# A change to a kernel

A Trainium2 kernel in raw Bass for eight cores. Each change is traced through the code before it is run; then its result is given, and at the end why.

## The inputs

The reference program's inputs, by name, type and shape, before any split over the cores:

~~~text
L0_attn_x: float32 [16, 256, 128]
L0_attn_in_proj_w: float32 [512, 128]
L0_attn_conv_w: float32 [256, 1, 4]
L0_attn_conv_b: float32 [256]
L0_attn_x_proj_w: float32 [40, 256]
L0_attn_dt_proj_w: float32 [256, 8]
L0_attn_dt_proj_b: float32 [256]
L0_attn_A_log: float32 [256, 16]
L0_attn_D: float32 [256]
L0_attn_out_proj_w: float32 [128, 256]
L0_attn_ln1_g: float32 [128]
L0_attn_ln1_b: float32 [128]
L0_attn_ln2_g: float32 [128]
L0_attn_ln2_b: float32 [128]
L0_attn_ffn_w1: float32 [512, 128]
L0_attn_ffn_b1: float32 [512]
L0_attn_ffn_w2: float32 [128, 512]
L0_attn_ffn_b2: float32 [128]
L0_ffn_Wg: float32 [8, 128, 512]
L0_ffn_Wu: float32 [8, 128, 512]
L0_ffn_Wd: float32 [8, 512, 128]
~~~

## The kernel

This version passes the check below. Parts that the changes do not touch are left out, as marked.

~~~python
from contextlib import ExitStack
import concourse.bass as bass
from concourse import mybir
F32 = mybir.dt.float32
F32R = mybir.dt.float32r
ALU = mybir.AluOpType
ACT = mybir.ActivationFunctionType
CORES = 8
P = 128
EPS = 1e-5
DMA = 16
TAPS = 4
NS = 16
PACK = {}
_at = 0
for _name, _n in (("g1", 1), ("b1", 1), ("g2", 1), ("b2", 1), ("conv_b", 2),
                  ("dt_b", 2), ("D", 2), ("ffn_b1", 4), ("A_log", 32)):
    PACK[_name] = (_at, _at + _n)
    _at += _n
PACKED = _at
PE_AT = {"sum_quad 0": 3.5, "sum_quad 1": 5.86, "sum_quad 2": 8.5, "sum_quad 3": 10.39, "out_proj": 11.14,
         "turn_h": 12.78, "ffn1 0": 13.001, "ffn1 1": 13.05, "ffn2 0": 13.13, "ffn1 2": 13.252,
         "ffn2 1": 13.253, "ffn1 3": 13.253, "ffn2 2": 13.752, "ffn2 3": 13.86,
         "turn_x": 15.2, "turn_y": 18.22}
DVE_AT = {"scan 0": -4.22, "read 0": -4.11, "scan 1": -3.11, "read 1": -2.11, "scan 2": -1.12, "scan 3": -0.7,
          "scan 4": -0.65, "read 2": -0.16, "read 3": 0.53, "read 4": 0.59, "scan 5": 1.19, "add_quad 0": 1.64,
          "scan 6": 1.74, "read 5": 1.74, "scan 7": 1.84, "read 6": 2.64, "scan 8": 2.74, "read 7": 2.95,
          "scan 9": 3.44, "scan 10": 3.63, "read 8": 3.64, "add_quad 1": 3.64, "read 9": 4.24, "read 10": 4.44,
          "scan 11": 4.84, "scan 12": 5.43, "read 11": 6.42, "scan 13": 6.52, "scan 14": 6.63, "read 12": 6.67,
          "add_quad 2": 6.73, "scan 15": 7.04, "read 13": 7.05, "read 14": 7.14, "read 15": 8.99,
          "add_quad 3": 8.991, "gate": 9.64, "norm2": 10.03, "norm2_end": 11.311, "norm3": 13.56,
          "norm3_end": 13.561, "split_x": 14.42, "norm4": 18.92, "norm4_end": 19.67}
ACT_AT = {"split_hi 5": 2.5, "split_hi 6": 3, "split_down 0": 8.36, "split_down 1": 9, "split_hi 7": 9.39,
          "split_down 2": 10, "split_down 3": 11.25, "split_down 4": 11.25, "turned_h": 12.25, "relu 0": 12.35,
          "relu 1": 12.59, "relu 2": 12.98, "relu 3": 13.001, "split_down 5": 13.5, "split_down 6": 14.25,
          "split_down 7": 14.5, "high_x": 14.78, "take_sum": 17.14}
POOL_AT = {"rsqrt 1 0": -0.89, "rsqrt 2 0": 4.11, "first 0": 5.5, "second 0": 7.25, "first 1": 9.11,
           "second 1": 11, "first 2": 14.5, "second 2": 15.74, "split_lo 5": 15.74, "first 3": 15.74,
           "split_lo 6": 15.74, "split_lo 7": 15.74, "split_down 0": 15.741, "residuals": 15.742,
           "rsqrt 1 1": 15.743, "split_down 1": 15.75, "split_down 2": 15.753, "split_down 3": 15.9,
           "split_down 4": 15.91, "rsqrt 2 1": 15.99, "split_down 5": 15.99, "split_down 6": 15.99,
           "split_down 7": 15.99}
def placed(table, start, end):
    for key in sorted((k for k, at in table.items() if start <= at < end), key=table.get):
        name, *numbers = key.split()
        yield name, [int(n) for n in numbers]
def build(nc, x, packed, conv_rows, win, xproj, dtproj, wout, w1, w2, ffn_b2, wg, wu, wd, bc_dram, out):
    NCH, L, DM = x.shape
    NE, _, FF = wg.shape
    NJ = L // P
    DI = win.shape[1] // 2
    NT = DI // P
    WIDE = NT * L
    FT = FF // P
    PAIRS = NE * FT // 2
    FFT = w1.shape[1] // P
    BC = 2 * NS
    XP = xproj.shape[1]
    LO = 64
    DA_RING, W_RING, H_RING, HC_RING, STAGE_RING, B_RING, C_RING = 14, 6, 3, 4, 3, 4, 4
    NQ = NS // 2
    NR = NS // 4
    TOTAL = NCH * NS
    SPLITS = range(PAIRS - 2, NCH * PAIRS - 2)
    assert DM == P and NT == 2 and NCH == 2 and NJ == 2 and WIDE == 512
    with ExitStack() as ctx:
        def sb(name, shape, dt=F32):
            return ctx.enter_context(nc.sbuf_tensor(name, shape, dt))
        def bank(name):
            return ctx.enter_context(nc.psum_tensor(name, [P, 512], F32))
        def sem(name):
            return ctx.enter_context(nc.semaphore(name))
        par = sb("par", [P, PACKED])
        a_neg = sb("a_neg", [P, NT, NS])
        win_sb = sb("win_sb", [P, 2 * DI])
        wconv = sb("wconv", [P, TAPS, DI])
        xproj_sb = sb("xproj_sb", [P, NT, XP])
        dtw = sb("dtw", [XP, DI])
        dtw_hi = sb("dtw_hi", [XP, DI], F32R)
        dtw_lo = sb("dtw_lo", [XP, DI], F32R)
        wout_sb = sb("wout_sb", [P, NT, DM])
        w1_sb = sb("w1_sb", [P, FFT * P])
        w2_sb = sb("w2_sb", [P, FFT, DM])
        b2_rows = sb("b2_rows", [P, DM])
        w_stage = sb("w_stage", [P, STAGE_RING, 2, FF])
        w_hi = sb("w_hi", [P, NE, 2, FF], F32R)
        w_lo = sb("w_lo", [P, NE, 2, FF], F32R)
        w_down = sb("w_down", [P, NE, FF])
        ident = sb("ident", [P, P])
        ident_r = sb("ident_r", [P, P], F32R)
        diag_d = sb("diag_d", [P, NT, P])
        idle = sb("idle", [P, 256], mybir.dt.bfloat16)
        pick = sb("pick", [XP, BC])
        pick_r = sb("pick_r", [XP, BC], F32R)
        minus_half = sb("minus_half", [P, NJ])
        xf = sb("xf", [P, NCH, NJ, DM])
        xb = sb("xb", [P, NCH, NJ, DM])
        xn = sb("xn", [P, NCH, NJ, DM])
        xnT = sb("xnT", [P, NCH, TAPS - 1 + L])
        xc = sb("xc", [P, NCH, WIDE])
        sz = sb("sz", [P, NCH, WIDE])
        bc = sb("bc", [XP, NCH, L], F32R)
        dt = sb("dt", [P, NCH, WIDE])
        u = sb("u", [P, NCH, WIDE])
        bc_raw = dtw[0:BC, :]
        b_rep = sb("b_rep", [P, B_RING, 2 * L])
        c_rep = sb("c_rep", [P, C_RING, 2 * L])
        with ExitStack() as scans_only:
            dA = scans_only.enter_context(nc.sbuf_tensor("dA", [P, DA_RING, NT, L], F32))
            w = scans_only.enter_context(nc.sbuf_tensor("w", [P, W_RING, WIDE], F32))
        wd_hi = sb("wd_hi", [P, NE, FF], F32R)
        wd_lo = sb("wd_lo", [P, NE, FF], F32R)
        hm_hi = sb("hm_hi", [P, 2, 2 * L], F32R)
        hm_lo = sb("hm_lo", [P, 2, 2 * L], F32R)
        assert 2 * NE * FF + 4 * 2 * L == (DA_RING + W_RING) * WIDE
        h = sb("h", [P, H_RING, WIDE])
        hc = sb("hc", [P, HC_RING, WIDE])
        conv_sb = hc[:, 0:2, :].rearrange("p a b -> p (a b)")
        y2 = win_sb
        x1 = sb("x1", [P, L])
        xs = dt[:, :, 0:L]
        hT = sb("hT", [P, L])
        fh = wconv
        x_hi = sb("x_hi", [P, NCH, L], F32R)
        x_lo = sb("x_lo", [P, NCH, L], F32R)
        sg = sb("sg", [P, 2, 2 * L])
        hm = sb("hm", [P, 2, 2 * L])
        yT = hT
        res = xn
        stats = sb("stats", [P, 4, NCH, NJ, 6])
        mv = sb("mv", [P, 4, NCH, NJ, 2])
        ve = sb("ve", [P, 4, NCH, NJ])
        rstd = sb("rstd", [P, 4, NCH, NJ])
        ps_g = [bank("ps_g0"), bank("ps_g1")]
        ps_u = [bank("ps_u0"), bank("ps_u1")]
        ps_m = bank("ps_m")
        ps_b = bank("ps_b")
        ps_c = bank("ps_c")
        ps_y = bank("ps_y")
        ps_cs = [ps_c, ps_b]
        ps_dt = [ps_y, ps_u[0]]
        par_loaded, conv_loaded, win_loaded = sem("par_loaded"), sem("conv_loaded"), sem("win_loaded")
        xproj_loaded, dtw_loaded, tailw_loaded, b2_loaded, xb_ready = sem("xproj_loaded"), sem("dtw_loaded"), sem("tailw_loaded"), sem("b2_loaded"), sem("xb_ready")
        x_loaded = [sem(f"x_loaded{c}") for c in range(NCH)]
        stage_loaded = [sem(f"stage_loaded{r}") for r in range(STAGE_RING)]
        wd_loaded = [sem(f"wd_loaded{e}") for e in range(NE)]
        bc_stored, stored = sem("bc_stored"), sem("stored")
        b_loaded = [sem(f"b_loaded{r}") for r in range(B_RING)]
        c_loaded = [sem(f"c_loaded{r}") for r in range(C_RING)]
        zeroed, ident_made, consts_made, pick_steps = sem("zeroed"), sem("ident_made"), sem("consts_made"), sem("pick_steps")
        a_exp, a_made, diag_made = sem("a_exp"), sem("a_made"), sem("diag_made")
        wconv_made, dtw_split = sem("wconv_made"), sem("dtw_split")
        w_hi_made, w_lo_made = sem("w_hi_made"), sem("w_lo_made")
        wd_hi_made, wd_lo_made = sem("wd_hi_made"), sem("wd_lo_made")
        ln_steps = [sem(f"ln_steps{k}") for k in range(4)]
        ln_var = [sem(f"ln_var{k}") for k in range(4)]
        ln_rstd = [sem(f"ln_rstd{k}") for k in range(4)]
        ln_done = [sem(f"ln_done{k}") for k in range(4)]
        turned = [sem(f"turned{k}") for k in range(4)]
        xnT_ready, conv_done, z_done, xc_ready, sz_ready = (
            sem("xnT_ready"), sem("conv_done"), sem("z_done"), sem("xc_ready"), sem("sz_ready"))
        xproj_done, bc_hi, bc_ready, dt_done = sem("xproj_done"), sem("bc_hi"), sem("bc_ready"), sem("dt_done")
        dt_ready, u_ready = sem("dt_ready"), sem("u_ready")
        b_spread, b_copied, bc_rows, c_spread = sem("b_spread"), sem("b_copied"), sem("bc_rows"), sem("c_spread")
        w_first, dA_ready, w_ready, scanned, read_out, y_summed, dx_added, first_added, second_added, quad_added = (
            sem("w_first"), sem("dA_ready"), sem("w_ready"), sem("scanned"), sem("read_out"), sem("y_summed"), sem("dx_added"),
            sem("first_added"), [sem("second_added_pool"), sem("second_added_dve")], sem("quad_added"))
        y2_ready, out_done, x1_ready, xs_ready, hT_ready, xs1_ready = (
            sem("y2_ready"), sem("out_done"), sem("x1_ready"), sem("xs_ready"), sem("hT_ready"), sem("xs1_ready"))
        ffn1_done, fh_ready, ffn2_done, x2_ready = sem("ffn1_done"), sem("fh_ready"), sem("ffn2_done"), sem("x2_ready")
        x_hi_ready, x_lo_ready = sem("x_hi_ready"), sem("x_lo_ready")
        gates_full, ups_full, silu_ready, hm_ready, hm_hi_ready, hm_lo_ready, down_done = (
            sem("gates_full"), sem("ups_full"), sem("silu_ready"), sem("hm_ready"), sem("hm_hi_ready"),
            sem("hm_lo_ready"), sem("down_done"))
        yT_ready, res_ready = sem("yT_ready"), sem("res_ready")
        def col(name, k=0):
            return par[:, PACK[name][0] + k:PACK[name][0] + k + 1]
        def tile(t):
            return slice(t * L, (t + 1) * L)
        def blk(j):
            return slice(j * P, (j + 1) * P)
        def split_turn(e):
            return (e - SPLITS.start // 2) % NE
        def slot(c, n):
            return hc[:, (n + c * (n // 4)) % HC_RING, :]
        def since(eng, s, value):
            if value > 0:
                eng.wait_ge(s, value)
        def twice(a):
            return a.unsqueeze(1).to_broadcast([P, NT, L])
        def both(a):
            return a.rearrange("p (t l) -> p t l", t=NT)
        block = ctx.enter_context(nc.Block())
        @block.sync
        def _(sp):
            def load_expert(e):
                since(sp, w_hi_made, e - STAGE_RING + 1)
                since(sp, w_lo_made, e - STAGE_RING + 1)
                slot = w_stage[:, e % STAGE_RING, :, :]
                done = stage_loaded[e % STAGE_RING]
                sp.dma_start(slot[:, 0, :], wg[e, :, :]).then_inc(done, DMA)
                sp.dma_start(slot[:, 1, :], wu[e, :, :]).then_inc(done, DMA)
            def load_down(e):
                sp.dma_start(w_down[:, e, :].rearrange("p (k d) -> p k d", d=DM),
                             wd[e, :, :].rearrange("(k p) d -> p k d", p=P)).then_inc(wd_loaded[e], DMA)
            def store_bc(c):
                sp.wait_ge(bc_rows, c + 1)
                sp.dma_start(bc_dram[c, :, :], bc_raw[:, :]).then_inc(bc_stored, DMA)
                sp.wait_ge(bc_stored, DMA * (c + 1))
            def load_b(c, q):
                g = c * NQ + q
                since(sp, w_ready, 2 * (g - B_RING) + 1)
                sp.dma_start(b_rep[:, g % B_RING, :].rearrange("p (i l) -> p i l", i=2),
                             bc_dram[c, 2 * q:2 * q + 2, :].unsqueeze(0).to_broadcast([P, 2, L])
                             ).then_inc(b_loaded[g % B_RING], DMA)
            def load_c(q):
                since(sp, read_out, NS + 2 * (q - C_RING + 1) if q >= C_RING else 0)
                sp.dma_start(c_rep[:, q % C_RING, :].rearrange("p (i l) -> p i l", i=2),
                             bc_dram[1, NS + 2 * q:NS + 2 * q + 2, :].unsqueeze(0).to_broadcast([P, 2, L])
                             ).then_inc(c_loaded[q % C_RING], DMA)
            def store(c):
                sp.wait_ge(res_ready, c + 1)
                sp.dma_start(out[c, :, :].rearrange("(j p) d -> p j d", p=P), res[:, c, :, :]).then_inc(stored, DMA)
            for c in range(NCH):
                sp.dma_start(xf[:, c, :, :], x[c, :, :].rearrange("(j p) d -> p j d", p=P)).then_inc(x_loaded[c], DMA)
                if c == 0:
                    sp.dma_start(win_sb[:, :], win).then_inc(win_loaded, DMA)
            sp.dma_start(xproj_sb[:, :, :], xproj.rearrange("(t p) n -> p t n", p=P)).then_inc(xproj_loaded, DMA)
            sp.dma_start(dtw[:, :], dtproj).then_inc(dtw_loaded, DMA)
            for e in range(STAGE_RING):
                load_expert(e)
            store_bc(0)
            for q in range(1, B_RING):
                load_b(0, q)
            for e in range(STAGE_RING, 6):
                load_expert(e)
            sp.dma_start(wout_sb[:, :, :], wout.rearrange("(t p) n -> p t n", p=P)).then_inc(tailw_loaded, DMA)
            sp.dma_start(w1_sb[:, :], w1).then_inc(tailw_loaded, DMA)
            sp.dma_start(w2_sb[:, :, :], w2.rearrange("(k p) n -> p k n", p=P)).then_inc(tailw_loaded, DMA)
            for q in range(B_RING, NQ):
                load_b(0, q)
            for e in range(NE):
                load_down(e)
            store_bc(1)
            for q in range(NQ):
                load_b(1, q)
                load_c(q)
                if q == NQ - 3:
                    load_expert(6)
                    load_expert(7)
            for c in range(NCH):
                store(c)
            sp.wait_ge(stored, DMA * NCH)
        @block.tensor
        def _(pe):
            mm = nc.tensor.matmul
            def turn(k, c, dst, src):
                for j in range(NJ):
                    last = nc.tensor.transpose(dst[:, blk(j)], src[:, blk(j)], ident[:, :])
                last.then_inc(turned[k], 1)
            def wake(times, dst):
                pe.wait_ge(zeroed, 1)
                for _ in range(times):
                    mm(dst[:, 0:256], idle[:, 0:P], idle[:, :], start=True, stop=True)
            def turn1(c):
                pe.wait_ge(ln_done[0], c + 1)
                pe.wait_ge(ident_made, 1)
                turn(0, c, ps_g[c], xn[:, c, :, :].rearrange("p j d -> p (j d)"))
            def conv(c, t):
                if t == 0:
                    pe.wait_ge(xnT_ready, c + 1)
                since(pe, xc_ready, NT * (c - 1) + t + 1)
                for k in range(TAPS):
                    pe.wait_ge(wconv_made, k + 1)
                    last = mm(ps_u[t][:, 0:L], wconv[:, k, blk(t)], xnT[:, c, k:k + L],
                              start=(k == 0), stop=(k == TAPS - 1))
                last.then_inc(conv_done, 1)
            def z(c):
                pe.wait_ge(xnT_ready, c + 1)
                pe.wait_ge(win_loaded, DMA)
                for t in range(NT):
                    last = mm(ps_g[c][:, tile(t)], win_sb[:, DI + t * P:DI + (t + 1) * P],
                              xnT[:, c, TAPS - 1:], start=True, stop=True)
                last.then_inc(z_done, 1)
            def x_proj(c):
                pe.wait_ge(xc_ready, NT * (c + 1))
                pe.wait_ge(xproj_loaded, DMA)
                since(pe, bc_ready, c)
                for t in range(NT):
                    last = mm(ps_m[0:XP, 0:L], xproj_sb[:, t, :], xc[:, c, tile(t)], start=(t == 0), stop=(t == NT - 1))
                last.then_inc(xproj_done, 1)
            def dt_proj(c):
                pe.wait_ge(bc_ready, c + 1)
                pe.wait_ge(dtw_split, 2)
                since(pe, xc_ready, NT * NCH * c)
                for t in range(NT):
                    mm(ps_dt[c][:, tile(t)], dtw_hi[:, blk(t)], bc[:, c, :], start=True, stop=False)
                    last = mm(ps_dt[c][:, tile(t)], dtw_lo[:, blk(t)], bc[:, c, :], start=False, stop=True)
                last.then_inc(dt_done, 1)
            def spread(dst, c, n0, s):
                for i in range(2):
                    last = mm(dst[:, tile(i)], pick_r[:, n0 + i:n0 + i + 1].to_broadcast([XP, P]), bc[:, c, :],
                              start=True, stop=True)
                last.then_inc(s, 1)
            def spread_b():
                pe.wait_ge(bc_ready, 1)
                spread(ps_b, 0, 0, b_spread)
            def spread_c(q):
                pe.wait_ge(bc_ready, 1)
                if q == 1:
                    pe.wait_ge(w_first, 1)
                since(pe, read_out, 2 * (q - 1))
                spread(ps_cs[q % 2], 0, NS + 2 * q, c_spread)
            def sum_y(q):
                if q == 0:
                    pe.wait_ge(dt_ready, NT)
                    pe.wait_ge(diag_made, NT)
                    for t in range(NT):
                        mm(ps_y[:, tile(t)], diag_d[:, t, :], xc[:, 0, tile(t)], start=(t == 0), stop=False)
                for n in (2 * q, 2 * q + 1):
                    pe.wait_ge(read_out, n + 1)
                    mm(ps_y[:, :], ident[:, :], slot(0, n), start=False, stop=n == NS - 1).then_inc(y_summed, 1)
            def sum_quad(r):
                if r == 0:
                    pe.wait_ge(y2_ready, 1)
                pe.wait_ge(quad_added, r + 1)
                mm(ps_y[:, :], ident[:, :], slot(1, 4 * r), start=(r == 0), stop=(r == NR - 1)).then_inc(y_summed, 1)
            def add_in(a, dst):
                for j in range(NJ):
                    mm(dst[:, blk(j)], ident[:, :], a[:, j, :], start=(j == 0), stop=False)
            def out_proj(c, dst):
                if c == 0:
                    add_in(xf[:, c, :, :], dst)
                pe.wait_ge(y2_ready, c + 1)
                pe.wait_ge(tailw_loaded, 3 * DMA)
                for j in range(NJ):
                    for t in range(NT):
                        last = mm(dst[:, blk(j)], y2[:, t * L + j * P:t * L + (j + 1) * P], wout_sb[:, t, :],
                                  start=(c == 1 and j == 0 and t == 0), stop=(j == NJ - 1 and t == NT - 1))
                last.then_inc(out_done, 1)
            def turn23(k, c, dst):
                pe.wait_ge(ln_done[k], c + 1)
                turn(k, c, dst, xn[:, c, :, :].rearrange("p j d -> p (j d)"))
            def ffn1(c, f, dst):
                if f == 0:
                    pe.wait_ge(hT_ready, c + 1)
                mm(dst[:, 0:L], w1_sb[:, blk(f)], hT[:, :], start=True, stop=True).then_inc(ffn1_done, 1)
            def ffn2(c, f, dst):
                pe.wait_ge(fh_ready, FFT * c + f + 1)
                for j in range(NJ):
                    last = mm(dst[:, blk(j)], fh[:, f, blk(j)], w2_sb[:, f, :], start=(c == 1 and f == 0 and j == 0),
                              stop=(f == FFT - 1 and j == NJ - 1))
                if f == FFT - 1:
                    last.then_inc(ffn2_done, 1)
            def up(c, p):
# ... lines 356 to 358 left out
                if p == 0:
                    pe.wait_ge(x_hi_ready, c + 1)
                since(pe, hm_ready, g - 1)
                for part, dst, s in ((0, ps_g[p % 2], gates_full), (1, ps_u[p % 2], ups_full)):
                    for i in range(2):
# ... lines 364 to 370 left out
            def down(c, p):
                g, (e, half) = c * PAIRS + p, divmod(p, 2)
                acc = ps_m[:, 0:L]
                if p == 0:
                    if c == 0:
                        pe.wait_ge(bc_ready, NCH)
                    since(pe, yT_ready, c)
                    pe.wait_ge(consts_made, 3)
                    mm(acc, ident_r[:, :], x_hi[:, c, :], start=True, stop=False)
                    mm(acc, ident_r[:, :], x_lo[:, c, :], start=False, stop=False)
                split = g in SPLITS
                if split:
                    pe.wait_ge(hm_lo_ready, g - SPLITS.start + 1)
                    pe.wait_ge(wd_lo_made, split_turn(e) + 1)
                else:
                    pe.wait_ge(hm_ready, g + 1)
                    pe.wait_ge(wd_loaded[e], DMA)
                for i in range(2):
                    f, t, stop = blk(2 * half + i), tile(i), g in (PAIRS - 1, SPLITS.stop - 1) and i == 1
                    if split:
                        mm(acc, wd_hi[:, e, f], hm_hi[:, p % 2, t], start=False, stop=False)
                        mm(acc, wd_hi[:, e, f], hm_lo[:, p % 2, t], start=False, stop=False)
                        last = mm(acc, wd_lo[:, e, f], hm_hi[:, p % 2, t], start=False, stop=stop)
                    else:
                        last = mm(acc, w_down[:, e, f], hm[:, p % 2, t], start=False, stop=stop)
                last.then_inc(down_done, 1)
            def down_turned(p, dst):
                if p == PAIRS - 2:
                    pe.wait_ge(res_ready, 1)
                pe.wait_ge(hm_ready, PAIRS + p + 1)
                e, half = divmod(p, 2)
                pe.wait_ge(wd_loaded[e], DMA)
                for i in range(2):
                    for j in range(NJ):
                        last = mm(dst[:, blk(j)], hm[:, p % 2, i * L + j * P:i * L + (j + 1) * P],
                                  w_down[:, e, blk(2 * half + i)], start=(p == PAIRS - 2 and i == 0 and j == 0),
                                  stop=(p == PAIRS - 1 and i == 1 and j == NJ - 1))
                last.then_inc(down_done, 1)
            def add_turned(dst):
                pe.wait_ge(yT_ready, NCH)
                for j in range(NJ):
                    mm(dst[:, blk(j)], yT[:, blk(j)], ident[:, :], start=False, stop=False)
            def turn4(c, dst):
                pe.wait_ge(yT_ready, c + 1)
                turn(3, c, dst, yT)
            def front(c):
                for t in range(NT):
                    conv(c, t)
            wake(22, ps_b)
            turn1(0)
            wake(6, ps_b)
            front(0)
            turn1(1)
            x_proj(0)
            dt_proj(0)
            spread_b()
            spread_c(0)
            front(1)
            z(0)
            z(1)
            spread_c(1)
            for q in range(NQ):
                sum_y(q)
                if q + 2 < NQ:
                    spread_c(q + 2)
                if q == 2:
                    x_proj(1)
                if q == 3:
                    dt_proj(1)
            out_proj(0, ps_g[0])
            pe.wait_ge(bc_rows, NCH)
            wake(24, ps_m)
            pe.wait_ge(dt_ready, NT * NCH)
            turn23(1, 0, ps_u[0])
            pe.wait_ge(xs_ready, 1)
            add_in(xs[:, 0, :].rearrange("p (j d) -> p j d", d=DM), ps_g[0])
            wake(3, ps_m)
            for f, dst in enumerate((ps_g[1], ps_u[1], ps_m)):
                ffn1(0, f, dst)
            ffn2(0, 0, ps_g[0])
            ffn1(0, FFT - 1, ps_u[0])
            for f in range(1, FFT):
                ffn2(0, f, ps_g[0])
            wake(20, ps_m)
            turn23(2, 0, ps_g[1])
            wake(7, ps_m)
            def beside(start, end):
                for name, (i, *_) in ((name, numbers or [0]) for name, numbers in placed(PE_AT, start, end)):
                    if name == "sum_quad":
                        sum_quad(i)
                    if name == "out_proj":
                        out_proj(1, ps_b)
                    if name == "turn_h":
                        turn23(1, 1, ps_c)
                    if name == "ffn1":
                        ffn1(1, i, (ps_y, ps_b)[i % 2])
                    if name == "ffn2":
                        ffn2(1, i, ps_c)
                    if name == "turn_x":
                        turn23(2, 1, ps_y)
                    if name == "turn_y":
                        turn4(0, ps_b)
            for g in range(NCH * PAIRS):
                up(*divmod(g, PAIRS))
                beside(g, g + 0.5)
                if 2 <= g < SPLITS.stop + 2:
                    down(*divmod(g - 2, PAIRS))
                beside(g + 0.5, g + 1)
            down_turned(PAIRS - 2, ps_b)
            add_turned(ps_b)
            down_turned(PAIRS - 1, ps_b)
        @block.scalar
        def _(act):
            fn = nc.scalar.activation
            def evac1(c):
                act.wait_ge(turned[0], c + 1)
                act.wait_ge(par_loaded, DMA)
                fn(xnT[:, c, TAPS - 1:], ps_g[c][:, 0:L], ACT.Identity, scale=col("g1"), bias=col("b1")).then_inc(xnT_ready, 1)
            def silu_x(c, t):
                act.wait_ge(conv_done, NT * c + t + 1)
                fn(xc[:, c, tile(t)], ps_u[t][:, 0:L], ACT.Silu, bias=col("conv_b", t)).then_inc(xc_ready, 1)
            def silu_z(c):
                act.wait_ge(z_done, c + 1)
                fn(sz[:, c, :], ps_g[c][:, :], ACT.Silu).then_inc(sz_ready, 1)
            def softplus(c):
                nc.scalar.preload_act_table_set("softplus")
                act.wait_ge(dt_done, c + 1)
                for t in range(NT):
                    fn(dt[:, c, tile(t)], ps_dt[c][:, tile(t)], ACT.Softplus, bias=col("dt_b", t)).then_inc(dt_ready, 1)
                nc.scalar.preload_act_table_set("exp_and_others")
            def exps(c, n):
                g = c * NS + n
                act.wait_ge(dt_ready, NT * (c + 1))
                if n == 0 and c == 0:
                    act.wait_ge(a_made, 1)
                    act.wait_ge(zeroed, 3)
                since(act, scanned, g - DA_RING + 1)
                for t in range(NT):
                    last = fn(dA[:, g % DA_RING, t, 1:L], dt[:, c, t * L + 1:(t + 1) * L], ACT.Exp,
                              scale=a_neg[:, t, n:n + 1])
                last.then_inc(dA_ready, 1)
            def copy_b():
                act.wait_ge(b_spread, 1)
                fn(b_rep[:, 0, L:2 * L], ps_b[:, L:2 * L], ACT.Copy).then_inc(b_copied, 1)
            def take_bc(c):
                act.wait_ge(bc_ready, c + 1)
                since(act, bc_stored, DMA * c)
                fn(bc_raw[:, :], ps_m[0:BC, 0:L], ACT.Copy).then_inc(bc_rows, 1)
            def evac2(c, src):
                act.wait_ge(turned[1], c + 1)
                fn(hT[:, :], src[:, 0:L], ACT.Identity, scale=col("g2"), bias=col("b2")).then_inc(hT_ready, 1)
            def relu(c, f, src):
                act.wait_ge(ffn1_done, FFT * c + f + 1)
                since(act, ffn2_done, c)
                fn(fh[:, f, :], src[:, 0:L], ACT.Relu, bias=col("ffn_b1", f)).then_inc(fh_ready, 1)
            def split_x(c, src):
                act.wait_ge(turned[2], c + 1)
                fn(x_hi[:, c, :], src[:, 0:L], ACT.Copy).then_inc(x_hi_ready, 1)
            def split_hi(e):
                act.wait_ge(stage_loaded[e % STAGE_RING], 2 * DMA * (e // STAGE_RING + 1))
                fn(w_hi[:, e, :, :], w_stage[:, e % STAGE_RING, :, :], ACT.Copy).then_inc(w_hi_made, 1)
            def split_down(k):
                e = (SPLITS.start // 2 + k) % NE
                act.wait_ge(scanned, TOTAL)
                act.wait_ge(wd_loaded[e], DMA)
                fn(wd_hi[:, e, :], w_down[:, e, :], ACT.Copy).then_inc(wd_hi_made, 1)
            def silu(c, p):
                g = c * PAIRS + p
                act.wait_ge(gates_full, g + 1)
                since(act, hm_ready, g - 1)
                fn(sg[:, p % 2, :], ps_g[p % 2][:, :], ACT.Silu).then_inc(silu_ready, 1)
            def hm_high(g):
                act.wait_ge(hm_ready, g + 1)
                if g - 2 in SPLITS:
                    act.wait_ge(down_done, g - 1)
                    act.wait_ge(hm_lo_ready, g - 1 - SPLITS.start)
                fn(hm_hi[:, g % 2, :], hm[:, g % 2, :], ACT.Copy).then_inc(hm_hi_ready, 1)
            def take_sum(c):
                act.wait_ge(down_done, (PAIRS, SPLITS.stop)[c])
                since(act, turned[3], c)
                fn(yT[:, :], ps_m[:, 0:L], ACT.Copy).then_inc(yT_ready, 1)
            act.dma_start(par[:, :], packed).then_inc(par_loaded, DMA)
# ... lines 553 to 564 left out
            copy_b()
            for n in range(NS):
                exps(0, n)
                if n == 9:
# ... lines 569 to 577 left out
            for e in range(3, 5):
                split_hi(e)
            for n in range(NS):
                exps(1, n)
            nc.scalar.preload_act_table_set("silu_and_others")
# ... lines 583 to 602 left out
        def _(dve):
            tt, ts, stt = nc.vector.tensor_tensor, nc.vector.tensor_scalar, nc.vector.scalar_tensor_tensor
            def ln_stats(k, c, src):
                for j in range(NJ):
                    last = nc.vector.bn_stats(stats[:, k, c, j, :], src[:, blk(j)])
                last.then_inc(ln_steps[k], 1)
                dve.wait_ge(ln_steps[k], 2 * c + 1)
                for j in range(NJ):
                    last = nc.vector.bn_aggr(mv[:, k, c, j, :], stats[:, k, c, j, :])
                last.then_inc(ln_steps[k], 1)
                dve.wait_ge(ln_steps[k], 2 * c + 2)
                ts(ve[:, k, c, :], mv[:, k, c, :, 1], EPS, None, ALU.add).then_inc(ln_var[k], 1)
            def ln_norm(k, c, dst, src):
                dve.wait_ge(ln_rstd[k], c + 1)
                for j in range(NJ):
                    last = ts(dst[:, j, :], src[:, blk(j)], mv[:, k, c, j, 0:1], rstd[:, k, c, j:j + 1],
                              ALU.subtract, ALU.mult)
                return last
            def flat(c):
                return xf[:, c, :, :].rearrange("p j d -> p (j d)")
            def norm1(c):
                dve.wait_ge(x_loaded[c], DMA)
                ln_stats(0, c, flat(c))
            def evac1(c):
                dve.wait_ge(turned[0], c + 1)
                dve.wait_ge(par_loaded, DMA)
                ts(xnT[:, c, TAPS - 1:], ps_g[c][:, 0:L], col("g1"), col("b1"), ALU.mult, ALU.add).then_inc(xnT_ready, 1)
            def norm1_end(c):
                ln_norm(0, c, xn[:, c, :, :], flat(c)).then_inc(ln_done[0], 1)
            def scale_taps():
                dve.wait_ge(win_loaded, DMA)
                dve.wait_ge(conv_loaded, DMA)
                for k in range(TAPS):
                    tt(wconv[:, k, :], win_sb[:, 0:DI], conv_sb[:, k * DI:(k + 1) * DI], ALU.mult).then_inc(wconv_made, 1)
            def split_dtw():
                dve.wait_ge(dtw_loaded, DMA)
                nc.vector.tensor_copy(dtw_hi[:, :], dtw[:, :]).then_inc(dtw_split, 1)
                dve.wait_ge(dtw_split, 1)
                tt(dtw_lo[:, :], dtw[:, :], dtw_hi[:, :].bitcast(F32), ALU.subtract).then_inc(dtw_split, 1)
            def split_bc(c):
                dve.wait_ge(xproj_done, c + 1)
                nc.vector.tensor_copy(bc[:, c, :], ps_m[0:XP, 0:L]).then_inc(bc_hi, 1)
                dve.wait_ge(bc_hi, c + 1)
                tt(bc[LO:XP, c, :], ps_m[LO:XP, 0:L], bc[LO:XP, c, :].bitcast(F32), ALU.subtract).then_inc(bc_ready, 1)
            def dt_x(c):
                dve.wait_ge(dt_ready, NT * (c + 1))
                tt(u[:, c, :], dt[:, c, :], xc[:, c, :], ALU.mult).then_inc(u_ready, 1)
            def dbx():
                dve.wait_ge(u_ready, 1)
                dve.wait_ge(b_spread, 1)
                dve.wait_ge(b_copied, 1)
                tt(both(w[:, 0, :]), both(u[:, 0, :]), twice(ps_b[:, 0:L]), ALU.mult).then_inc(w_first, 1)
            def scan(c, n):
                g = c * NS + n
                dve.wait_ge(dA_ready, g + 1)
                dve.wait_ge(*((w_ready, g) if g else (w_first, 1)))
                since(dve, read_out, g - H_RING + 1)
                nc.vector.tensor_tensor_scan(h[:, g % H_RING, :], dA[:, g % DA_RING, :, :].rearrange("p t l -> p (t l)"),
                                             w[:, g % W_RING, :], 0.0, ALU.mult, ALU.add).then_inc(scanned, 1)
            def read(c, n):
                g = c * NS + n
                dve.wait_ge(scanned, g + 1)
                q = n // 2
                if c == 0:
                    dve.wait_ge(c_spread, q + 1)
                    c_pair = ps_cs[q % 2]
                else:
                    dve.wait_ge(c_loaded[q % C_RING], DMA * (q // C_RING + 1))
                    c_pair = c_rep[:, q % C_RING, :]
                r, i = divmod(n, 4)
                if c == 0 or r == 0:
                    since(dve, y_summed, g - HC_RING + 1)
                elif i == 0:
                    dve.wait_ge(first_added, r)
                elif i == 1:
                    dve.wait_ge(quad_added, r)
                elif i == 2:
                    dve.wait_ge(second_added[0], r)
                else:
                    dve.wait_ge(y_summed, NS + r)
                tt(both(slot(c, n)), both(h[:, g % H_RING, :]), twice(c_pair[:, tile(n % 2)]), ALU.mult).then_inc(read_out, 1)
            def scans(c, q):
                scan(c, 2 * q)
                scan(c, 2 * q + 1)
            def reads(c, q):
                read(c, 2 * q)
                read(c, 2 * q + 1)
            def add_quad(r):
                dve.wait_ge(first_added, r + 1)
                if r == NR - 1:
                    dve.wait_ge(read_out, TOTAL)
                    tt(slot(1, 4 * r + 2), slot(1, 4 * r + 2), slot(1, 4 * r + 3), ALU.add).then_inc(second_added[1], 1)
                    dve.wait_ge(second_added[1], 1)
                else:
                    dve.wait_ge(second_added[0], r + 1)
                tt(slot(1, 4 * r), slot(1, 4 * r), slot(1, 4 * r + 2), ALU.add).then_inc(quad_added, 1)
            def gate(c):
                dve.wait_ge(y_summed, NS + c * NR)
                dve.wait_ge(sz_ready, c + 1)
                since(dve, out_done, c)
                if c:
                    for t in range(NT):
                        stt(y2[:, tile(t)], xc[:, c, tile(t)], col("D", t), ps_y[:, tile(t)], ALU.mult, ALU.add).then_inc(dx_added, 1)
                    dve.wait_ge(dx_added, NT)
                tt(y2[:, :], y2[:, :] if c else ps_y[:, :], sz[:, c, :], ALU.mult).then_inc(y2_ready, 1)
            def norm2(c, src):
                dve.wait_ge(out_done, c + 1)
                if c:
                    tt(x1[:, :], flat(c), src[:, 0:L], ALU.add).then_inc(x1_ready, 1)
                    dve.wait_ge(x1_ready, 1)
                    src = x1
                ln_stats(1, c, src)
            def norm2_end(c, src):
                dve.wait_ge(turned[0], c + 1)
                ln_norm(1, c, xn[:, c, :, :], src).then_inc(ln_done[1], 1)
            def residuals(src):
                dve.wait_ge(xb_ready, 1)
                tt(xs[:, 0, :], xb[:, 0, :, :].rearrange("p j d -> p (j d)"), src[:, 0:L], ALU.add).then_inc(xs_ready, 1)
            def norm3(c, src):
                dve.wait_ge(ffn2_done, c + 1)
                if c:
                    dve.wait_ge(xs1_ready, 1)
                    tt(x1[:, :], xs[:, c, :], src[:, 0:L], ALU.add).then_inc(x2_ready, 1)
                    dve.wait_ge(x2_ready, 1)
                    src = x1
                ln_stats(2, c, src)
            def norm3_end(c, src):
                dve.wait_ge(turned[1], c + 1)
                ln_norm(2, c, xn[:, c, :, :], src).then_inc(ln_done[2], 1)
            def evac2(c, src):
                dve.wait_ge(turned[1], c + 1)
                ts(hT[:, :], src[:, 0:L], col("g2"), col("b2"), ALU.mult, ALU.add).then_inc(hT_ready, 1)
            def relu(c, f, src):
                dve.wait_ge(ffn1_done, FFT * c + f + 1)
                ts(fh[:, f, :], src[:, 0:L], col("ffn_b1", f), 0.0, ALU.add, ALU.max).then_inc(fh_ready, 1)
            def split_hi(e):
                dve.wait_ge(stage_loaded[e % STAGE_RING], 2 * DMA * (e // STAGE_RING + 1))
                nc.vector.tensor_copy(w_hi[:, e, :, :], w_stage[:, e % STAGE_RING, :, :]).then_inc(w_hi_made, 1)
            def high_x(c, src):
                dve.wait_ge(turned[2], c + 1)
                nc.vector.tensor_copy(x_hi[:, c, :], src[:, 0:L]).then_inc(x_hi_ready, 1)
            def split_x(c, src):
                dve.wait_ge(x_hi_ready, c + 1)
                tt(x_lo[:, c, :], src[:, 0:L], x_hi[:, c, :].bitcast(F32), ALU.subtract).then_inc(x_lo_ready, 1)
            def times(c, p):
                g = c * PAIRS + p
                dve.wait_ge(silu_ready, g + 1)
                dve.wait_ge(ups_full, g + 1)
                if g - 2 in SPLITS:
                    dve.wait_ge(hm_lo_ready, g - 1 - SPLITS.start)
                else:
                    since(dve, down_done, g - 1)
                tt(hm[:, p % 2, :], sg[:, p % 2, :], ps_u[p % 2][:, :], ALU.mult).then_inc(hm_ready, 1)
            def hm_low(g):
                dve.wait_ge(hm_hi_ready, g - SPLITS.start + 1)
                if g - 2 in SPLITS:
                    dve.wait_ge(down_done, g - 1)
                tt(hm_lo[:, g % 2, :], hm[:, g % 2, :], hm_hi[:, g % 2, :].bitcast(F32), ALU.subtract).then_inc(hm_lo_ready, 1)
            def norm4(c, src):
                if c == 0:
                    dve.wait_ge(turned[3], 1)
                else:
                    dve.wait_ge(down_done, NCH * PAIRS)
                ln_stats(3, c, src[:, 0:L])
            def norm4_end(c, src):
                ln_norm(3, c, res[:, c, :, :], src[:, 0:L]).then_inc(res_ready, 1)
# ... lines 769 to 789 left out
            dbx()
            for q in range(NQ):
                scans(0, q)
                reads(0, q)
# ... lines 794 to 847 left out
        def _(pool):
            tt = nc.gpsimd.tensor_tensor
            def rsqrt(k, c):
                pool.wait_ge(ln_var[k], c + 1)
                tt(rstd[:, k, c, :], ve[:, k, c, :], minus_half[:, :], ALU.pow).then_inc(ln_rstd[k], 1)
            def dbx(c, n):
                g = c * NS + n
                pool.wait_ge(u_ready, c + 1)
                q = c * NQ + n // 2
                if q == 0:
                    pool.wait_ge(b_copied, 1)
                else:
                    pool.wait_ge(b_loaded[q % B_RING], DMA * (q // B_RING + (q % B_RING > 0)))
                since(pool, scanned, g - W_RING + 1)
                tt(both(w[:, g % W_RING, :]), both(u[:, c, :]), twice(b_rep[:, q % B_RING, tile(n % 2)]),
                   ALU.mult).then_inc(w_ready, 1)
            def add(r, first, s):
                n = 4 * r + first
                pool.wait_ge(read_out, NS + n + 2)
                tt(slot(1, n), slot(1, n), slot(1, n + 1), ALU.add).then_inc(s, 1)
            def add_bias():
                pool.wait_ge(b2_loaded, DMA)
                for c in range(NCH):
                    pool.wait_ge(x_loaded[c], DMA)
                    tt(xb[:, c, :, :], xf[:, c, :, :], b2_rows[:, :].unsqueeze(1).to_broadcast([P, NJ, DM]),
                       ALU.add).then_inc(xb_ready, 1)
            def residuals():
                pool.wait_ge(xb_ready, NCH)
                pool.wait_ge(x1_ready, 1)
                tt(xs[:, 1, :], x1[:, :], xb[:, 1, :, :].rearrange("p j d -> p (j d)"), ALU.add).then_inc(xs1_ready, 1)
            def split_lo(e):
                pool.wait_ge(w_hi_made, e + 1)
                tt(w_lo[:, e, :, :], w_stage[:, e % STAGE_RING, :, :], w_hi[:, e, :, :].bitcast(F32),
                   ALU.subtract).then_inc(w_lo_made, 1)
            def split_down(k):
                e = (SPLITS.start // 2 + k) % NE
                pool.wait_ge(wd_hi_made, k + 1)
                tt(wd_lo[:, e, :], w_down[:, e, :], wd_hi[:, e, :].bitcast(F32), ALU.subtract).then_inc(wd_lo_made, 1)
# ... lines 886 to 902 left out
            for e in range(3):
                split_lo(e)
            for n in range(1, NS):
                dbx(0, n)
            for e in range(3, 5):
                split_lo(e)
            for n in range(-1, NS):
                if n >= 0:
                    dbx(1, n)
# ... lines 912 to 926 left out
def kernel(L0_attn_x, L0_attn_in_proj_w, L0_attn_conv_w, L0_attn_conv_b, L0_attn_x_proj_w, L0_attn_dt_proj_w,
# ... lines 928 to 933 left out
    def channels(a, tail=1):
        a = np.asarray(a).reshape(-1, P, tail)
        return a.transpose(1, 0, 2).reshape(P, -1)
    parts = {
        "g1": channels(L0_attn_ln1_g), "b1": channels(L0_attn_ln1_b),
        "g2": channels(L0_attn_ln2_g), "b2": channels(L0_attn_ln2_b),
        "conv_b": channels(L0_attn_conv_b), "dt_b": channels(L0_attn_dt_proj_b), "D": channels(L0_attn_D),
        "ffn_b1": channels(L0_attn_ffn_b1), "A_log": channels(L0_attn_A_log, NS),
    }
    xp = np.asarray(L0_attn_x_proj_w)
# ... lines 944 to 966 left out
    args = {k: nc.dram_tensor(k, v.shape, mybir.dt.from_np(v.dtype), kind="ExternalInput").ap()
            for k, v in in_maps[0].items()}
    out = nc.dram_tensor("out", in_maps[0]["x"].shape, F32, kind="ExternalOutput").ap()
    bc_dram = nc.dram_tensor("bc_dram", (per, 2 * NS, x.shape[1]), F32).ap()
    build(nc, **args, bc_dram=bc_dram, out=out)
    r = run_bass_kernel_spmd(nc, in_maps, core_ids=list(range(CORES)))
    return np.concatenate([r.results[i]["out"] for i in range(CORES)], axis=0)
~~~

## The check

Each version is built for the chip and then run in the instruction-level simulator with its race detector on. The run must end, and the outputs must be finite and agree with the reference within bounds. A version can fail by a data race, a semaphore race, a deadlock, NaN or inf, wrong values, a read of memory that it has not written, or a refusal by the build. The simulator fills memory that was never written with NaN and refuses most reads of bytes that still belong to an earlier tile.

## Change 1, to the kernel above

~~~diff
--- before.py
+++ after.py
@@ -18,7 +18,8 @@
     PACK[_name] = (_at, _at + _n)
     _at += _n
 PACKED = _at
-PE_AT = {"sum_quad 0": 3.5, "sum_quad 1": 5.86, "sum_quad 2": 8.5, "sum_quad 3": 10.39, "out_proj": 11.14,
+PE_AT = {"spread_c 2": 0.1, "spread_c 3": 1.5, "spread_c 4": 2.6, "spread_c 5": 3.7, "spread_c 6": 5.1,
+         "spread_c 7": 7.1, "sum_quad 0": 3.5, "sum_quad 1": 5.86, "sum_quad 2": 8.5, "sum_quad 3": 10.39, "out_proj": 11.14,
          "turn_h": 12.78, "ffn1 0": 13.001, "ffn1 1": 13.05, "ffn2 0": 13.13, "ffn1 2": 13.252,
          "ffn2 1": 13.253, "ffn1 3": 13.253, "ffn2 2": 13.752, "ffn2 3": 13.86,
          "turn_x": 15.2, "turn_y": 18.22}
@@ -57,7 +58,7 @@
     BC = 2 * NS
     XP = xproj.shape[1]
     LO = 64
-    DA_RING, W_RING, H_RING, HC_RING, STAGE_RING, B_RING, C_RING = 14, 6, 3, 4, 3, 4, 4
+    DA_RING, W_RING, H_RING, HC_RING, STAGE_RING, B_RING = 14, 6, 3, 4, 3, 4
     NQ = NS // 2
     NR = NS // 4
     TOTAL = NCH * NS
@@ -104,7 +105,6 @@
         u = sb("u", [P, NCH, WIDE])
         bc_raw = dtw[0:BC, :]
         b_rep = sb("b_rep", [P, B_RING, 2 * L])
-        c_rep = sb("c_rep", [P, C_RING, 2 * L])
         with ExitStack() as scans_only:
             dA = scans_only.enter_context(nc.sbuf_tensor("dA", [P, DA_RING, NT, L], F32))
             w = scans_only.enter_context(nc.sbuf_tensor("w", [P, W_RING, WIDE], F32))
@@ -146,7 +146,6 @@
         wd_loaded = [sem(f"wd_loaded{e}") for e in range(NE)]
         bc_stored, stored = sem("bc_stored"), sem("stored")
         b_loaded = [sem(f"b_loaded{r}") for r in range(B_RING)]
-        c_loaded = [sem(f"c_loaded{r}") for r in range(C_RING)]
         zeroed, ident_made, consts_made, pick_steps = sem("zeroed"), sem("ident_made"), sem("consts_made"), sem("pick_steps")
         a_exp, a_made, diag_made = sem("a_exp"), sem("a_made"), sem("diag_made")
         wconv_made, dtw_split = sem("wconv_made"), sem("dtw_split")
@@ -213,11 +212,6 @@
                 sp.dma_start(b_rep[:, g % B_RING, :].rearrange("p (i l) -> p i l", i=2),
                              bc_dram[c, 2 * q:2 * q + 2, :].unsqueeze(0).to_broadcast([P, 2, L])
                              ).then_inc(b_loaded[g % B_RING], DMA)
-            def load_c(q):
-                since(sp, read_out, NS + 2 * (q - C_RING + 1) if q >= C_RING else 0)
-                sp.dma_start(c_rep[:, q % C_RING, :].rearrange("p (i l) -> p i l", i=2),
-                             bc_dram[1, NS + 2 * q:NS + 2 * q + 2, :].unsqueeze(0).to_broadcast([P, 2, L])
-                             ).then_inc(c_loaded[q % C_RING], DMA)
             def store(c):
                 sp.wait_ge(res_ready, c + 1)
                 sp.dma_start(out[c, :, :].rearrange("(j p) d -> p j d", p=P), res[:, c, :, :]).then_inc(stored, DMA)
@@ -244,7 +238,6 @@
             store_bc(1)
             for q in range(NQ):
                 load_b(1, q)
-                load_c(q)
                 if q == NQ - 3:
                     load_expert(6)
                     load_expert(7)
@@ -305,12 +298,13 @@
             def spread_b():
                 pe.wait_ge(bc_ready, 1)
                 spread(ps_b, 0, 0, b_spread)
-            def spread_c(q):
-                pe.wait_ge(bc_ready, 1)
-                if q == 1:
-                    pe.wait_ge(w_first, 1)
-                since(pe, read_out, 2 * (q - 1))
-                spread(ps_cs[q % 2], 0, NS + 2 * q, c_spread)
+            def spread_c(c, q):
+                g = c * NQ + q
+                pe.wait_ge(bc_ready, c + 1)
+                if g == 1:
+                    pe.wait_ge(b_copied, 1)
+                since(pe, read_out, 2 * (g - 1))
+                spread(ps_cs[q % 2], c, NS + 2 * q, c_spread)
             def sum_y(q):
                 if q == 0:
                     pe.wait_ge(dt_ready, NT)
@@ -424,21 +418,23 @@
             x_proj(0)
             dt_proj(0)
             spread_b()
-            spread_c(0)
+            spread_c(0, 0)
             front(1)
             z(0)
             z(1)
-            spread_c(1)
+            spread_c(0, 1)
             for q in range(NQ):
                 sum_y(q)
                 if q + 2 < NQ:
-                    spread_c(q + 2)
+                    spread_c(0, q + 2)
                 if q == 2:
                     x_proj(1)
                 if q == 3:
                     dt_proj(1)
             out_proj(0, ps_g[0])
             pe.wait_ge(bc_rows, NCH)
+            spread_c(1, 0)
+            spread_c(1, 1)
             wake(24, ps_m)
             pe.wait_ge(dt_ready, NT * NCH)
             turn23(1, 0, ps_u[0])
@@ -458,6 +454,8 @@
                 for name, (i, *_) in ((name, numbers or [0]) for name, numbers in placed(PE_AT, start, end)):
                     if name == "sum_quad":
                         sum_quad(i)
+                    if name == "spread_c":
+                        spread_c(1, i)
                     if name == "out_proj":
                         out_proj(1, ps_b)
                     if name == "turn_h":
@@ -663,12 +661,8 @@
                 g = c * NS + n
                 dve.wait_ge(scanned, g + 1)
                 q = n // 2
-                if c == 0:
-                    dve.wait_ge(c_spread, q + 1)
-                    c_pair = ps_cs[q % 2]
-                else:
-                    dve.wait_ge(c_loaded[q % C_RING], DMA * (q // C_RING + 1))
-                    c_pair = c_rep[:, q % C_RING, :]
+                dve.wait_ge(c_spread, c * NQ + q + 1)
+                c_pair = ps_cs[q % 2]
                 r, i = divmod(n, 4)
                 if c == 0 or r == 0:
                     since(dve, y_summed, g - HC_RING + 1)
~~~

### Trace

1. The hunks in order.
 - `PE_AT`: six keys, `"spread_c 2": 0.1` to `"spread_c 7": 7.1`.
 - Ring constants: `C_RING` leaves; buffer `c_rep` leaves SBUF; the semaphores `c_loaded` leave.
 - Sync queue: `load_c` and its call leave, with its wait on `read_out`.
 - `spread_c(c, q)`: takes the chunk, uses g = c*NQ + q, `bc[:, c, :]`, banks `ps_c`/`ps_b`, and for g == 1 waits on `b_copied` where it waited on `w_first`.
 - Tensor body: three calls renamed; `spread_c(1, 0)` and `spread_c(1, 1)` added after `out_proj(0, ...)`.
 - `beside`: dispatches `spread_c(1, i)`.
 - `read`: always waits on `c_spread` and reads `ps_cs[q % 2]`.

2. Names and space. No printed line still uses `c_rep`, `c_loaded`, `C_RING` or `load_c`. SBUF shrinks by 4 × 512 × 4 = 8192 bytes per partition. `slot` inside `load_expert` and the rings of `load_b` are untouched. The sync queue loses only waits, so nothing there can stall longer than before.

3. Operands of the chunk-1 spreads. The stationary operand is `pick_r[:, n0 + i:n0 + i + 1].to_broadcast([XP, P])` with n0 = NS + 2q. For q = 0 the columns are 16 and 17; for q = 7 they are 30 and 31, and `pick_r` has BC = 32 columns. The moving operand `bc[:, 1, :]` is written by `split_bc(1)`, whose second instruction raises `bc_ready` to 2. The call waits on `bc_ready` >= c + 1 = 2. The two writes land in columns 0:256 and 256:512 of one bank, each with start and stop, so neither accumulates. The Trainium skill's PSUM page says a first matmul clears the bank's bits but not the data, so the second start leaves the first half's values intact. The read in `read` takes one input from PSUM and one from SBUF (`h`), which the same page permits for VectorE.

4. Semaphore values of `c_spread`. Chunk 0 raises it to 8. Chunk 1, q = 0 makes it 9, and q = 7 makes it 16. `read(1, n)` waits on 8 + q + 1: n = 0 waits on 9, n = 6 (q = 3) on 12, n = 15 on 16. All increments come from the tensor queue, in order of q, since the table positions 0.1, 1.5, 2.6, 3.7, 5.1, 7.1 rise with q.

5. Are the banks free in chunk 1? `since(pe, read_out, 2 * (g - 1))`:
 - g = 8 waits on 14, covering chunk-0 reads 0 to 13; `ps_c` was last read by n = 12 and 13.
 - g = 9 waits on 16, covering n = 14 and 15 on `ps_b`.
 - g = 12 (q = 4) waits on 22, covering chunk-1 reads 0 to 5; `ps_c` was last read by n = 4 and 5, with q = 2.
 - g = 15 waits on 28, covering n = 10 and 11 on `ps_b`.
 Each refill therefore follows the reads of that bank's previous occupant.
 `out_proj(1, ps_b)` at 11.14 waits on `y2_ready` >= 2. `gate(1)` before it waits on `y_summed` >= 20, which follows every read. `turn_h` into `ps_c` comes later still. `wake` uses `ps_m` here. These overlaps close.

6. Can the tensor queue and the vector queue block each other? `spread_c 2` at 0.1 needs reads 0 and 1, placed at -4.11 and -2.11; those need `c_spread` 9, issued before the expert loop. `spread_c 3` at 1.5 needs read 3 at 0.53. `spread_c 4` at 2.6 needs read 5 at 1.74, which waits on `quad_added` 1 from `add_quad 0` at 1.64. `spread_c 5` at 3.7 needs read 7 at 2.95, which waits on `y_summed` 17 from `sum_quad 0`, issued at 3.5, ahead of it. `spread_c 6` at 5.1 needs read 9 at 4.24. `spread_c 7` at 7.1 needs read 11 at 6.42, which waits on `y_summed` 18 from `sum_quad 1` at 5.86. In the other direction, reads 4, 6, 8, 10, 12 and 14 at 0.59, 2.64, 3.64, 4.44, 6.67 and 7.14 need spreads at 0.1, 1.5, 2.6, 3.7, 5.1 and 7.1. No cycle appears among these; how the vector loop sets `times` beside its table is left out, so this is limited to the printed tables.

7. The changed wait at g == 1. Old: `pe.wait_ge(w_first, 1)`. New: `pe.wait_ge(b_copied, 1)`. The call is `spread_c(0, 1)`, whose destination is `ps_cs[1]`, that is `ps_b`. Its other waits are `bc_ready` >= 1 and `since(pe, read_out, 2 * (1 - 1))`; the value is 0, so `since` issues nothing.
 Who still reads `ps_b` from `spread_b`? There are two readers:
 - ScalarE `copy_b`: `fn(b_rep[:, 0, L:2 * L], ps_b[:, L:2 * L], ACT.Copy).then_inc(b_copied, 1)`, columns 256:512.
 - VectorE `dbx`: `tt(both(w[:, 0, :]), both(u[:, 0, :]), twice(ps_b[:, 0:L]), ALU.mult).then_inc(w_first, 1)`, columns 0:256.
 The new wait covers the first reader. Does it cover the second? `dbx` itself has `dve.wait_ge(b_copied, 1)` before the multiply. So `b_copied` = 1 releases the VectorE read and the TensorE write together; it precedes the read and says nothing about its end.

8. Could another line order the `dbx` read before that write? On the tensor queue, `spread_c(0, 1)` follows `front(1)`, `z(0)` and `z(1)`. Their waits are `xnT_ready` >= 2, `xc_ready` up to 2, `wconv_made`, and `win_loaded`.
 - `xc_ready` comes from ScalarE `silu_x`, which waits on `conv_done`, not on `w_first`.
 - `xnT_ready` 2 comes from an `evac1` on VectorE or ScalarE, whose call is left out. After `dbx()` the vector queue prints scans and reads, and the first scan's read needs `c_spread`. A VectorE increment after `dbx` could lie only in left-out lines past those printed. A ScalarE `evac1(1)` carries no wait on `w_first`.
 - `z` needs nothing from `dbx`.
 `w_first` is now waited on by `scan(0, 0)` alone, on VectorE. `sum_y(0)`, which waits on `read_out` and hence would follow `dbx`, is issued after `spread_c(0, 1)`.
 A VectorE `evac1(1)` hidden after the chunk-0 loop would leave `front(1)` and then `spread_c(0, 1)` waiting behind read 2, which itself needs `c_spread` 2; the original kernel would hang that way, so that placement is excluded by its passing.
 The write and the read stay unordered.

9. What the overlap means. The write's first half is `tile(0)`, columns 0:256 of `ps_b`, exactly the columns `dbx` reads, on all 128 partitions. It is also one bank on every quadrant, and the Trainium skill's PSUM page states that a TensorE write beside a VectorE read on one bank and quadrant is a collision that the hardware does not arbitrate. `w[:, 0, :]` could take the C row where the B row was meant.

10. Weighing. The chunk-1 spreads are covered by `read_out`, `bc_ready` and `c_spread`, the space shrinks, and the printed order shows no cycle. The missing edge between the `dbx` read and the second C spread is present on every schedule, early in the run, and a race detector sees it even where timing happens to keep values right. Wrong values would be a consequence. The forecast is a data race on `ps_b`.

Verdict before the run: it fails with a data race (chance of passing: 4 in 100).

### Result

The version failed with a data race.

~~~text
PsumBankConflict: PSUM bank conflict (core 0): PE WRITE(ps_b) and the earlier DVE READ(ps_b) both use PSUM bank 5, partitions 0-31, and nothing orders them: the earlier instruction is DVE instruction #34 and engine PE is only synchronized with DVE instructions through #30.
Prior Instruction I-1595 : DVE TensorTensor wait:S[b_copied]>=1 out=[dt.float32@w_set:[[3072, 128], [1, 512]]] in=[dt.float32@u_set:[[1024, 128], [1, 512]], dt.float32@ps_b_set:[[512, 128], [0, 2], [1, 256]]] op=AluOpType.mult  update:S[w_first]++1
Current Instruction I-234 :  PE Matmult wait:S[b_copied]>=1 out=[dt.float32@ps_b_set:[[512, 128], [1, 256]]] in=[dt.float32r@bc_set:[[512, 104], [1, 256]], dt.float32r@pick_r_set+18:[[32, 104], [0, 128]]] start_tensor_calc=True stop_tensor_calc=True tile_size=(128, 128) tile_position=(0, 0) 
~~~

## Trying a fix

Step 7 found this fault. The message's I-1595 is the `dbx` multiply, DVE instruction #34, and I-234 is the first matmul of `spread_c(0, 1)`; both wait on `b_copied` >= 1, and PE knows DVE only through #30. A repair can wait on `w_first`, which already implies `b_copied`.

~~~diff
--- before.py
+++ after.py
@@ -303,5 +303,5 @@
                 pe.wait_ge(bc_ready, c + 1)
                 if g == 1:
-                    pe.wait_ge(b_copied, 1)
+                    pe.wait_ge(w_first, 1)
                 since(pe, read_out, 2 * (g - 1))
                 spread(ps_cs[q % 2], c, NS + 2 * q, c_spread)
~~~

`w_first` rises when the `dbx` multiply completes, and `dbx` itself waits on `b_copied`, so both readers of `ps_b` are done before the second C spread. The kernel before the change used this wait, so it adds no cycle. The banks of chunk 1 are guarded by `read_out`. The remaining risk is a second fault in the table order against left-out vector lines, or a reader of `ps_b` or `ps_c` between the chunks; the printed lines show none. Chance of passing: 85 in 100.

The patched version passed the check.

The run confirms that ordering `spread_c(0, 1)` after `w_first` ends the race and that no second fault was hidden behind it; the patched version was not run on a chip. The patch cures the fault. It gives up only the overlap of that spread with the end of the `dbx` multiply, as the kernel did before the change; the chunk-1 spreads and the removal of `c_rep` stay. The printed code shows no other place to mend.

## Why change 1 failed

The rule: an overwrite of a PSUM bank has to follow the completion of the last read there, and a count that the reader itself waits on shows only that the read may begin. Before the change `w_first`, raised when the `dbx` multiply completes, protected `ps_b`.

A chip would be harmed if the two overlap (not run): the Trainium skill's PSUM page states that a TensorE write beside a VectorE read of one bank and quadrant raises a collision and is not arbitrated.

The trace in hindsight. The forecast was right. Step 7 decided it, by listing both readers of `ps_b` and seeing that `b_copied` precedes the second one. Step 2 has a false line: "The sync queue loses only waits". The removed `load_c` also held the `dma_start` into `c_rep` with its increment of `c_loaded`, eight calls in all, one per q in `range(NQ)`. The queue does gain no wait, but "nothing there can stall longer" does not follow: its `w_ready` and `res_ready` waits hang on scans and reads that now wait for the spreads on the tensor queue. Step 8 rests partly on left-out lines: it weighs a hidden `evac1` only after the chunk-0 loop, not inside it after the q = 0 reads. The message settles that doubt, since it finds PE synchronized with DVE only up to a point before `dbx`. Step 6 leaned on the unseen vector loop; the patched version, with the same tables, ran without a deadlock.

To carry over. When a wait that guards the overwrite of a PSUM bank is swapped for another, list every engine still reading that bank and check that the new count, or a wait or program order that remains, puts the write after each of them has finished, not merely after it may start.
